# A change to a kernel

A Trainium2 kernel in raw Bass. Each change is traced through the code before it is run; then its result is given, and at the end why.

## The inputs

From the reference program:

~~~python
kernel_name = 'mk_seq_preln_d2_jaxref_r8_b5bab5'
~~~

The reference program's inputs, by name, type and shape:

~~~text
L0_attn_seq: float32 [2, 1024, 128]
L0_attn_ln_g: float32 [128]
L0_attn_ln_b: float32 [128]
L0_attn_in_proj_w: float32 [512, 128]
L0_attn_conv_w: float32 [256, 4]
L0_attn_conv_b: float32 [256]
L0_attn_x_proj_w: float32 [40, 256]
L0_attn_dt_proj_w: float32 [256, 8]
L0_attn_dt_proj_b: float32 [256]
L0_attn_A_log: float32 [256, 16]
L0_attn_D: float32 [256]
L0_attn_out_proj_w: float32 [128, 256]
L0_attn_res_scale: float32 []
L0_ffn_gate_W: float32 [128, 8]
L0_ffn_gate_b: float32 [8]
L0_ffn_W1: float32 [8, 128, 256]
L0_ffn_b1: float32 [8, 256]
L0_ffn_W2: float32 [8, 256, 128]
L0_ffn_b2: float32 [8, 128]
L0_ffn_ln_gamma: float32 [128]
L0_ffn_ln_beta: float32 [128]
L1_attn_Wq: float32 [6, 128, 128]
L1_attn_Wk: float32 [6, 128, 128]
L1_attn_bq: float32 [6, 128]
L1_attn_bk: float32 [6, 128]
L1_attn_ln1_w: float32 [6, 128]
L1_attn_ln1_b: float32 [6, 128]
L1_attn_ln2_w: float32 [6, 128]
L1_attn_ln2_b: float32 [6, 128]
L1_attn_ln3_w: float32 [6, 128]
L1_attn_ln3_b: float32 [6, 128]
L1_attn_W1: float32 [6, 512, 128]
L1_attn_b1: float32 [6, 512]
L1_attn_W2: float32 [6, 128, 512]
L1_attn_b2: float32 [6, 128]
L1_ffn_w_gate: float32 [352, 128]
L1_ffn_w_up: float32 [352, 128]
L1_ffn_w_down: float32 [128, 352]
~~~

## The kernel

This version passes the check below. Parts that the changes do not touch are left out, as marked.

~~~python
from contextlib import ExitStack
import concourse.bass as bass
from concourse import mybir
F32 = mybir.dt.float32
BF16 = mybir.dt.bfloat16
ALU = mybir.AluOpType
ACT = mybir.ActivationFunctionType
AX = mybir.AxisListType
T, D, NT = 2048, 128, 16
B, L, RT = 2, 1024, 8
NL, NHEAD, DH = 6, 16, 8
EPS = 1e-5
# ... lines 13 to 15 left out
I_, NBL, GT = 352, 22, 2
# ... lines 17 to 57 left out
GATE = {"PE": {-6: "etr", -5: "egate", -2: "eot", 0: "b0", 2: "b1", 10: "trb"},
        "ACT": {-6: "etr", -4: "eexp", -2: "eot", 0: "b0", 2: "b1", 10: "trb"},
        "DVE": {-8: "bn0", -7: "n0", -4: "gl", -3: "top", 9: "bo"},
        "POOL": {-8: "pow0", 4: "bet"}}
AFTER = {"PE": {17: "pjt", 18: "pjq00 pjq01", 19: "pjq10 pjq11"},
         "ACT": {17: "pjc", 18: "pjo0", 19: "pjo1"},
         "DVE": {2: "f0", 9: "f1 bn1", 10: "n1 bn2", 12: "n2"},
         "POOL": {9: "pow1", 10: "pow2", 19: " ".join(f"sp{i:02d}" for i in range(16))}}
# ... lines 66 to 75 left out
def norms():
    order = [(0, 0)] + [(int(x[2]), j) for p in range(UNITS + 20) for j, x in beside("DVE", p) if x[:2] == "bn"]
    assert order == [(0, 0)] + [(int(x[3]), j) for p in range(UNITS + 20) for j, x in beside("POOL", p) if x[:3] == "pow"]
# ... lines 79 to 84 left out
def seventh_bank():
    table, last = {}, None
    for p in range(UNITS + 20):
        for j, x in beside("PE", p):
            if x in EXPERTS:
                table[x, j] = last
                name, per, add = EXPERTS[x]
                last = (name, per * j + add)
# ... lines 93 to 98 left out
BLOCK_DUE = {"PE": {},
             "ACT": {(3, "b"): "evac"},
             "DVE": {(5, "m"): "turn"},
             "POOL": {(3, "f"): "rel0 rel1"}}
TILE_DUE = {"PE": {(5, "h"): "attend0 attend1", (6, "g"): "attend2 attend3"},
            "ACT": {},
            "DVE": {(7, "m"): "add1 bn0"},
            "POOL": {}}
HALF_DUE = {"PE": {(17, "h"): "h2t", (18, "h"): "ff1_00 ff1_01", (19, "g"): "ff1_10 ff1_11",
# ... lines 108 to 112 left out
            "DVE": {(11, "e"): "bn10 bn11", (12, "m"): "bn12 bn13", (29, "e"): "add2", (30, "e"): "bn20 bn21 bn22",
                (31, "m"): "bn23"},
            "POOL": {(7, "f"): "pv0", (8, "f"): "pw0", (9, "f"): "ln00 ln01 ln02 ln03 ln04 ln05 ln06",
                (10, "d"): "ln07", (12, "d"): "pv1", (13, "f"): "pw1", (14, "d"): "ln10", (14, "f"): "ln11 ln12",
                (15, "f"): "ln13", (16, "f"): "ln14 ln15 ln16 ln17", (17, "f"): "hb0", (18, "f"): "hb1",
                (31, "d"): "pv2", (33, "d"): "pw2", (35, "f"): "ln20", (36, "d"): "ln21", (36, "f"): "ln22",
                (37, "d"): "ln23", (37, "f"): "ln24", (38, "d"): "ln25", (38, "f"): "ln26", (39, "d"): "ln27", (39, "f"): "fin",
# ... lines 120 to 141 stand in the diff
    order = [x for at in LAST["DVE"] for x in LAST["DVE"][at].split() if x[:2] in ("qt", "qh")]
    assert order == [x.replace("rq", "qt").replace("rh", "qh") for at in LAST["POOL"] for x in LAST["POOL"][at].split() if x[:2] in ("rq", "rh")]
    return {x: i for i, x in enumerate(order)}
def sixth_bank():
    table, before = {}, ("evac", BLOCKS)
    for x in [x for at in LAST["PE"] for x in LAST["PE"][at].split()]:
        if x[:2] in ("tq", "dn"):
            table[x] = before
            before = ("xqt", int(x[2]) + 1) if x[0] == "t" else ("resid", GT * int(x[2]) + 1)
# ... lines 151 to 173 left out
def emptied_before():
    table, last = {}, None
    pieces = [(j - 4, x) for u in range(UNITS + 20) for j, x in beside("PE", u)]
    for n, p in pieces + [x for q in range(STEPS) for place in "gh" for x in due("PE", q, place)]:
        if p in EMPTIED:
            table[p, n] = last
            name, per, add = EMPTIED[p]
            last = (name, per * n + add)
# ... lines 182 to 184 left out
        self.nc, self.ctx = nc, ctx
    def __missing__(self, name):
        self[name] = self.ctx.enter_context(self.nc.semaphore("s_" + name))
        return self[name]
# ... lines 189 to 197 stand in the diff
    with ctx:
        s = Sems(nc, ctx)
        V, A_, G, PE_ = nc.vector, nc.scalar, nc.gpsimd, nc.tensor
        def sbuf(c, name, shape, dt=F32):
            return c.enter_context(nc.sbuf_tensor(name, shape, dt))
        bank = [ctx.enter_context(nc.psum_tensor(f"bank{i}", [128, 1024], F32)) for i in range(4)]
        def pb(i):
            return bank[i // 2][:, (i % 2) * 512:(i % 2) * 512 + 512]
        X = sbuf(ctx, "X", [128, NT, D])
        ident = sbuf(ctx, "ident", [128, 128])
# ... lines 208 to 250 left out
        KS = sbuf(pk, "KS", [128, 2, NHEAD, L], BF16)
# ... lines 252 to 268 left out
        R = sbuf(pm, "R", [128, NT, D])
        RTr = sbuf(pm, "RTr", [128, T])
        OT = sbuf(pm, "OT", [16, 512])
        EN = [ln_mem(pm, f"en{i}", NT) for i in range(3)]
# ... lines 273 to 286 left out
        ZA = sbuf(pt, "ZA", [128, 2, 4, 128])
        HB = sbuf(pt, "HB", [128, 4, 128])
# ... lines 289 to 291 left out
        RZ = sbuf(pt, "RZ", [128, 4, 2])
        st = sbuf(pt, "st", [128, 2, 3, 4, 6])
        smp = sbuf(pt, "smp", [128, 2, 3, 4, 4])
        rz2 = sbuf(pt, "rz2", [128, 2])
        scr = io["scratch"]
# ... lines 297 to 303 stand in the diff
        def rel_of(r0):
            return bass.AP(rel[:, :].tensor, 992 - r0, [[1920, 128], [128, 8], [1, 32]])
        def wl(l, name, a, n):
            return WL[l % 2][:, wo[name] + a:wo[name] + a + n]
        room, used = KS[:, :, :, :].rearrange("p b h t -> p (b h t)").bitcast(F32), [0]
        def part(n):
            used[0] += n
            return room[:, used[0] - n:used[0]]
        XN, XQ = (part(NT * D).rearrange("p (n d) -> p n d", n=NT) for _ in range(2))
        XQT = part(T)
        QA, QP = (part(2 * GT * I_).rearrange("p (k n) -> p k n", k=2) for _ in range(2))
# ... lines 315 to 323 stand in the diff
            return half // 4, half // 2 % 2, half % 2, half // 2
        def next_h(half):
            l, b, hf, u = unit(half)
            return H[:, (u + 2) % 3, 4 * hf:4 * hf + 4, 0:128]
        def w_(name, a=0, n=None):
# ... lines 329 to 337 left out
        def side_pe(e, k, p):
# ... lines 339 to 345 left out
            if p == "trx":
                e.wait_ge(s["xn"], 5 * k + 4)
                for t in range(4):
                    inst = PE_.transpose(o[:, t * 128:t * 128 + 128], XNA[:, t, :], ident[:, :])
                inst.then_inc(s["trx"], 1)
            elif p[:4] == "conv":
# ... lines 352 to 357 left out
                inst = PE_.matmul(o, WX[:, j, c * 128:c * 128 + 128], XT[:, b, h * CH + j:h * CH + j + CH], start=(j == 0), stop=(j == 3))
                if j == 3:
                    inst.then_inc(s["conv"], 1)
            elif p[0] == "z":
                c = int(p[1])
                PE_.matmul(o, w_("in_proj", 256 + c * 128, 128), XT[:, b, 3 + h * CH:3 + h * CH + CH], start=True, stop=True).then_inc(s["zproj"], 1)
            elif p in ("xpbc", "xpdt"):
# ... lines 365 to 367 left out
                for c in range(2):
                    inst = PE_.matmul(o[0:m, :], w_(n, m * c, m), XS[:, c, toks(k)], start=(c == 0), stop=(c == 1))
                inst.then_inc(s["xproj"], 1)
            elif p == "btp":
                for t in range(4):
                    for c in range(2):
                        inst = PE_.matmul(o[:, 16 * t:16 * t + 16], XS[:, c, k * CH + 128 * t:k * CH + 128 * t + 128], w_("xp_b", 16 * c, 16),
                                          start=(c == 0), stop=(c == 1))
                inst.then_inc(s["btp"], 1)
            elif p[:3] == "dtp":
                c = int(p[3])
                e.wait_ge(s["dr"], k + 1)
                PE_.matmul(o, w_("dtw", c * 128, 128)[0:8, :], DR[:, :], start=True, stop=True).then_inc(s["dtp"], 1)
# ... lines 381 to 394 left out
        def scan_pe(e):
# ... lines 396 to 409 left out
            def spread(g):
# ... lines 411 to 415 left out
                PE_.matmul(pb(2 + g % 2), sel[:, st_, :], BC3[:, toks(k)], start=True, stop=True).then_inc(s["spread"], 1)
            def ysum(n):
# ... lines 418 to 421 left out
                PE_.matmul(pb(c), ident[:, :], hC[:, n % 4, :], start=(n % 32 < 2), stop=(n % 32 >= 30)).then_inc(s["y"], 1)
# ... lines 423 to 434 left out
        def fence_pe(e, k):
# ... lines 436 to 438 left out
            PE_.matmul(bank[3][0:1, 1023:1024], ident[:, 0:1], ident[:, 0:1], start=True, stop=True).then_inc(s["fence_pe"], 1)
# ... lines 440 to 546 left out
        def attention_pe(e):
# ... lines 548 to 576 left out
            for q in range(STEPS):
# ... lines 578 to 580 left out
                for n, p in due("PE", q, "g"):
# ... lines 582 to 586 left out
                for p in last("PE", q, "g"):
                    ffn_pe(e, p)
                for n, p in due("PE", q, "h"):
# ... lines 590 to 592 left out
                for p in last("PE", q, "h"):
                    ffn_pe(e, p)
        def ffn_pe(e, p):
            j = int(p[2]) if p[2:] else 0
            if p == "wt":
                e.wait_ge(s["fp4w"], 2)
                e.wait_ge(s["exp"], N)
                for i in range(6):
                    inst = PE_.transpose(pb(i // 3)[:, (i % 3) * 128:(i % 3) * 128 + 128], wg[:, i, :], ident[:, :])
                for i in range(3):
                    w = min(128, 352 - i * 128)
                    inst = PE_.transpose(pb(2)[0:w, i * 128:i * 128 + 128], wd[:, i * 128:i * 128 + w], ident[:, :])
                inst.then_inc(s["wt"], 1)
            elif p[:2] == "tq":
                e.wait_ge(s["requant"], QUANT[f"qt{j}"] + 1)
                e.wait_ge(s[SIXTH[p][0]], SIXTH[p][1])
                for t in range(4):
                    inst = PE_.transpose(pb(6)[:, t * 128:t * 128 + 128], XQ[:, 4 * j + t, :], ident[:, :])
                inst.then_inc(s["tr_q"], 1)
            elif p[:2] == "gu":
# ... lines 613 to 615 left out
                for i in range(GT * j, GT * j + GT):
                    if i >= 2:
                        e.wait_ge(s["swiglu"], i - 1)
                    for a in range(2):
                        inst = PE_.matmul(pb(2 * (i % 2) + a)[:, 0:I_], XQT[:, i * 128:i * 128 + 128], wT[:, a, 0:I_], start=True, stop=True)
                    inst.then_inc(s["gateup"], 1)
            elif p[:2] == "ht":
                e.wait_ge(s["requant"], QUANT[f"qh{j}"] + 1)
                for t in range(GT):
                    i = GT * j + t
                    if i >= 2:
                        e.wait_ge(s["ht_out"], i - 1)
                    for c in range(3):
                        w = min(128, I_ - c * 128)
                        inst = PE_.transpose(pb(4 + t)[0:w, c * 128:c * 128 + 128], HQ[:, j % 2, t, c * 128:c * 128 + w], ident[:, :])
                    inst.then_inc(s["ht"], 1)
            else:
                for t in range(GT):
                    i = GT * j + t
                    e.wait_ge(s["ht_out"], i + 1)
                    if t == 0:
                        e.wait_ge(s[SIXTH[p][0]], SIXTH[p][1])
                    elif j:
# ... lines 639 to 647 stand in the diff
            fence_pe(e, 1)
            experts_pe(e)
            fence_pe(e, 2)
            attention_pe(e)
        def side_act(e, k, p):
            b, h = divmod(k, 2)
            par = k % 2
            if p == "xt":
                e.wait_ge(s["trx"], k + 1)
                A_.activation(XT[:, b, 3 + h * CH:3 + h * CH + CH], pb(BANKS["trx", k][0]), ACT.Identity, bias=c_("ln_b"),
                              scale=c_("ln_g")).then_inc(s["xt"], 1)
            elif p[:4] == "silu":
                c = int(p[4]) % 2
                if int(p[4]) < 2:
                    e.wait_ge(s["conv"], 2 * k + c + 1)
                    A_.activation(XS[:, c, toks(k)], pb(BANKS[f"conv{4 * c}", k][0]), ACT.Silu, bias=c_("conv_b", c, 1)).then_inc(s["silu"], 1)
                else:
                    e.wait_ge(s["zproj"], 2 * k + c + 1)
                    A_.activation(Z[:, c, toks(k)], pb(BANKS[f"z{c}", k][0]), ACT.Silu).then_inc(s["silu"], 1)
            elif p == "hi":
                e.wait_ge(s["xproj"], 2 * k + 1)
                A_.activation(BC3[0:96, toks(k)], pb(BANKS["xpbc", k][0])[0:96, :], ACT.Copy).then_inc(s["bc_hi"], 1)
            elif p == "dr":
# ... lines 671 to 673 left out
                A_.activation(DR[:, :], pb(BANKS["xpdt", k][0])[0:8, :], ACT.Copy).then_inc(s["dr"], 1)
            elif p == "mid":
# ... lines 676 to 678 left out
                A_.activation(MB[:, :], rest[:, :], ACT.Copy).then_inc(s["bc_mid"], 1)
            elif p == "bt":
                e.wait_ge(s["btp"], k + 1)
                A_.activation(BT[:, par, :, :], pb(BANKS["btp", k][0])[:, 0:64].rearrange("p (t n) -> p t n", t=4), ACT.Copy).then_inc(s["bt"], 1)
            elif p[:3] == "abs":
# ... lines 684 to 688 left out
                A_.activation(DT[:, par, c, :], o, ACT.Relu, bias=c_("dt_b", c, 1))
                A_.activation(E1[:, c, :], o, ACT.Abs, bias=c_("dt_b", c, 1)).then_inc(s["dt_abs"], 1)
            elif p == "exp":
                e.wait_ge(s["dt_abs"], 2 * k + 2)
                A_.activation(E1[:, :, :], E1[:, :, :], ACT.Exp, scale=-1.0).then_inc(s["dt_exp"], 1)
            elif p == "ln":
                e.wait_ge(s["dt_one"], k + 1)
                A_.activation(E2[:, :, :], E2[:, :, :], ACT.Ln).then_inc(s["dt_ln"], 1)
            else:
                c = int(p[2])
                e.wait_ge(s["utp"], 2 * k + c + 1)
                A_.activation(UT[:, par, :, c * 128:c * 128 + 128], pb(BANKS[f"utp{c}", k][0]).rearrange("p (t d) -> p t d", t=4),
                              ACT.Copy).then_inc(s["ut"], 1)
        def scan_act(e):
            e.wait_ge(s["tiny"], 1)
            e.wait_ge(s["ld_cst"], 16)
            A_.activation(Aneg[:, :], c_("A_log"), ACT.Exp).then_inc(s["a_exp"], 1)
# ... lines 706 to 708 left out
            for p in range(-4, CSTEPS + 32):
                if 0 <= p < CSTEPS:
                    g, c = divmod(p, 2)
                    k, st_ = divmod(g, 16)
                    if c == 0:
# ... lines 714 to 719 left out
                        for t in range(4):
                            A_.activation(dBT[:, g % 2, t, :], UT[:, k % 2, t, :], ACT.Copy, scale=BT[:, k % 2, t, st_:st_ + 1]).then_inc(s["dbt"], 1)
                    if p >= 4:
                        e.wait_ge(s["scan"], p - 3)
                    A_.activation(dA[:, p % 4, :], DT[:, k % 2, c, :], ACT.Exp, scale=Aneg[:, c * 16 + st_:c * 16 + st_ + 1]).then_inc(s["decay"], 1)
# ... lines 725 to 729 left out
        def fence_act(e, k):
            A_.activation(tiny[0:1, 1:2], tiny[0:1, 0:1], ACT.Copy).then_inc(s["fence_act"], 1)
            e.wait_ge(s["fence_act"], k)
            e.wait_ge(s["fence_pe"], k)
        def expert_act(e, j, p, scan=False):
            if p == "etr":
                e.wait_ge(s["etr"], j + 1)
                A_.activation(RTr[:, toks(j)], bank7(p, j, scan), ACT.Copy).then_inc(s["rt"], 1)
            elif p == "eexp":
                e.wait_ge(s["gl"], 2 * j + 2)
                A_.activation(GL[:, tiles(j), :], GL[:, tiles(j), :], ACT.Exp).then_inc(s["gate_exp"], 1)
            elif p == "eot":
# ... lines 742 to 744 left out
                A_.activation(OT[:, :], bank7(p, j, scan)[0:16, :], ACT.Copy).then_inc(s["ot"], 1)
            elif p in ("b0", "b1"):
# ... lines 747 to 750 left out
                A_.activation(EO[i][:, j % 2, :, :], pb(6).rearrange("p (n d) -> p n d", n=4), ACT.Copy).then_inc(s["eo"], 1)
            else:
                e.wait_ge(s["trb"], j + 1)
                A_.activation(RTr[:, toks(j)], pb(6), ACT.Copy).then_inc(s["rtb"], 1)
        def experts_act(e):
            for n in range(UNITS + 20):
                if n < UNITS:
                    ex = n % 8
                    for hc in range(2):
# ... lines 760 to 762 left out
                        A_.activation(HS[:, n % 3, hc, :], pb(2 * (n % 2) + hc), ACT.Relu, bias=c_("moe_b1", ex * 2 + hc, 1)).then_inc(s["hs"], 1)
# ... lines 764 to 768 left out
        def post_act(e, n, p):
            l = n // 4
            o = pb(7)
            if p == "evac":
# ... lines 773 to 775 left out
                A_.activation(acc[:, n % 2, :], pb(6), ACT.Exp, scale=1.0 / NHEAD).then_inc(s["evac"], 1)
            elif p == "h2c":
                e.wait_ge(s["h2t"], n + 1)
                A_.activation(hT[:, :], o, ACT.Copy).then_inc(s["h2c"], 1)
            elif p[:2] == "re":
# ... lines 781 to 786 left out
                A_.activation(fT[:, fc, :], o, ACT.Relu, bias=wl(l, "b1", fc, 1)).then_inc(s["relu"], 1)
            elif p == "pjc":
                e.wait_ge(s["pjt"], n + 5)
                A_.activation(hT[:, :], o, ACT.Copy).then_inc(s["pjc"], 1)
            elif p in ("pjo0", "pjo1"):
                i = int(p[3])
                bq = bqs[:, (l + 1) % 2:(l + 1) % 2 + 1]
                if n % 4 == 0 and i == 0:
                    e.wait_ge(s[f"ld_wl{(l + 1) % 2}"], 16 * ((l + 1) // 2 + 1))
                    A_.activation(bq, wl(l + 1, "bqk", 0, 1), ACT.Copy, scale=ISD).then_inc(s["bq"], 1)
# ... lines 797 to 800 left out
                if i == 0:
                    A_.activation(QF[:, 0, :], o, ACT.Identity, bias=bq, scale=ISD).then_inc(s["pjo"], 1)
                else:
                    A_.activation(QF[:, 1, :], o, ACT.Identity, bias=wl(l + 1, "bqk", 1, 1)).then_inc(s["pjo"], 1)
        def attention_act(e):
            def soft(x):
# ... lines 807 to 812 left out
                A_.activation(E[:, x % NE, :], bank[x % 3][:, :], ACT.Exp, bias=NM[:, x % 4:x % 4 + 1],
                              accum_out=ZS[:, pair % 4, j:j + 1]).then_inc(s["exp"], 1)
            for q in range(STEPS):
                for j, place in enumerate("ab"):
# ... lines 817 to 820 left out
                    for p in last("ACT", q, place):
                        ffn_act(e, p)
        def ffn_act(e, p):
            j = int(p[2]) if p[2:] else 0
            if p == "wt":
                e.wait_ge(s["wt"], 1)
                A_.activation(wT[:, 0, :], pb(0)[:, 0:384], ACT.Copy)
                A_.activation(wT[:, 1, :], pb(1)[:, 0:384], ACT.Copy)
                A_.activation(wdT[:, 0:2, :], pb(2)[:, 0:256].rearrange("p (n d) -> p n d", n=2), ACT.Copy)
                A_.activation(wdT[0:96, 2, :], pb(2)[0:96, 256:384], ACT.Copy).then_inc(s["wt_out"], 1)
            elif p[:2] == "nx":
                e.wait_ge(s["ln_nb"], j + 1)
                for i in range(4 * j, 4 * j + 4):
                    A_.activation(XN[:, i, :], X[:, i, :], ACT.Identity, bias=lnb[:, i:i + 1], scale=lrs[:, i:i + 1]).then_inc(s["ln_out"], 1)
            elif p[:2] == "xq":
                e.wait_ge(s["tr_q"], j + 1)
                A_.activation(XQT[:, j * 512:j * 512 + 512], pb(6), ACT.Copy).then_inc(s["xqt"], 1)
            elif p[:2] == "si":
                for i in range(GT * j, GT * j + GT):
                    e.wait_ge(s["gateup"], i + 1)
# ... lines 841 to 854 stand in the diff
            experts_act(e)
            fence_act(e, 2)
            attention_act(e)
        def side_dve(e, own, k, p):
            r = slice(4 * k, 4 * k + 4)
            if p == "bn":
                e.wait_ge(s[f"ld_x{k}"], 16)
                for i in range(4 * k, 4 * k + 4):
                    V.bn_stats(xst[:, i, :], X[:, i, :]).then_inc(s["xbn"], 1)
# ... lines 864 to 870 left out
            elif p == "xn":
# ... lines 872 to 874 left out
                for t in range(4):
                    V.tensor_scalar(XNA[:, t, :], X[:, 4 * k + t, :], xmv[:, 4 * k + t, 0:1], xrs[:, k, 1, t:t + 1],
# ... lines 877 to 885 left out
            elif p == "one":
                e.wait_ge(s["dt_exp"], k + 1)
                own.then(V.tensor_scalar(E2[:, :, :], E1[:, :, :], 1.0, None, ALU.add))
                V.scalar_tensor_tensor(E1[:, :, :], E2[:, :, :], 1.0, E1[:, :, :], ALU.subtract, ALU.subtract).then_inc(s["dt_one"], 1)
            elif p == "sum":
                e.wait_ge(s["dt_ln"], k + 1)
                e.wait_ge(s["dt_one"], k + 1)
                own.then(V.tensor_tensor(E2[:, :, :], E2[:, :, :], E1[:, :, :], ALU.subtract))
# ... lines 894 to 903 left out
            else:
                e.wait_ge(s["seq_res"], 4 * k + 4)
                e.wait_ge(s["outp"], k + 1)
                V.scalar_tensor_tensor(X[:, r, :], pb(BANKS["outp", k][0]).rearrange("p (n d) -> p n d", n=4), c_("res"), X[:, r, :],
                                       ALU.mult, ALU.add).then_inc(s["x1"], 1)
        def scan_dve(e, own):
            V.memset(tiny[:, :], 0.0).then_inc(s["tiny"], 1)
            for k, p in in_order("DVE", 0):
# ... lines 912 to 915 left out
                if p == "xn":
                    e.wait_ge(s["ld_wa"], 16)
                    V.tensor_copy(sel[0:96, :, :], w_("e3")[0:96, :].unsqueeze(2).to_broadcast([96, 16, 128])).then_inc(s["sel"], 1)
# ... lines 919 to 949 left out
        def expert_dve(e, own, j, p, scan=False):
            r = tiles(j)
            if p[:2] == "bn":
                k = int(p[2])
                m = NORM[k, j]
                st_, mv, va, rs, nb = EN[k]
                src = X if k != 1 else R
# ... lines 957 to 962 left out
                for i in range(4 * j, 4 * j + 4):
                    V.bn_stats(st_[:, i, :], src[:, i, :]).then_inc(s["ebn"], 1)
# ... lines 965 to 969 left out
            elif p in ("n0", "n1", "n2"):
                k = int(p[1])
                st_, mv, va, rs, nb = EN[k]
# ... lines 973 to 975 left out
                for i in range(4 * j, 4 * j + 4):
                    dst = H[:, j // 2, i % 8, 0:128] if k == 2 else R[:, i, :]
                    src = R if k == 1 else X
# ... lines 979 to 985 left out
                if k == 1:
                    own.then(V.tensor_tensor(R[:, r, :], R[:, r, :], mb[:, 8:136].unsqueeze(1).to_broadcast([128, 4, 128]), ALU.mult))
                    e.wait_ge(s["beta_in"], j + 1)
                    V.tensor_tensor(X[:, r, :], X[:, r, :], R[:, r, :], ALU.add).then_inc(s["xout"], 1)
            elif p == "gl":
                g = GL[:, r, :]
                e.wait_ge(s["gate"], j + 1)
                V.tensor_tensor(g, bank7("egate", j, scan)[:, 0:32].rearrange("p (n e) -> p n e", e=8),
                                mb[:, 0:8].unsqueeze(1).to_broadcast([128, 4, 8]), ALU.add).then_inc(s["gl"], 1)
                e.wait_ge(s["gl"], 2 * j + 1)
                own.then(V.tensor_reduce(kk[:, :], g, AX.X, ALU.max))
                V.tensor_tensor(g, g, kk[:, :].unsqueeze(2).to_broadcast([128, 4, 8]), ALU.subtract).then_inc(s["gl"], 1)
# ... lines 998 to 1030 left out
        def experts_dve(e, own):
            for n in range(UNITS + 20):
# ... lines 1033 to 1044 left out
                for j, p in beside("DVE", n):
                    expert_dve(e, own, j, p)
        def post_dve(e, n, p):
# ... lines 1048 to 1054 left out
            elif p == "add1":
                o, a, r = pb(7), n // 4 % 2, n % 4
                e.wait_ge(s["attend"], 4 * n + 4)
                V.reciprocal(rz2[:, n % 2:n % 2 + 1], o[:, 128:129]).then_inc(s["rz2"], 1)
# ... lines 1059 to 1069 left out
            else:
                k, a, t = int(p[2]), n % 2, int(p[3])
                src = (ZA[:, a], ZA[:, a], HB)[k]
                if k == 1:
                    e.wait_ge(s["tln"], 12 * n + 1 + t)
# ... lines 1075 to 1091 stand in the diff
                    return
                e.wait_ge(s["scores"], x + 1)
                if x >= 4:
                    e.wait_ge(s["exp"], x - 3)
                V.tensor_reduce(NM[:, x % 4:x % 4 + 1], bank[x % 3][:, :], AX.X, ALU.max, negate=True).then_inc(s["rowmax"], 1)
            rowmax(0)
            for q in range(STEPS):
                rowmax(2 * q + 1)
                if 0 <= q - 1 < PAIRS:
# ... lines 1101 to 1104 left out
                    V.reciprocal(RZ[:, pair % 4, :], ZS[:, pair % 4, :]).then_inc(s["rz"], 1)
                for n, p in due("DVE", q, "m"):
                    post_dve(e, n, p)
                rowmax(2 * q + 2)
                for p in last("DVE", q, "m"):
                    ffn_dve(e, own, p)
                for n, p in due("DVE", q, "e"):
                    post_dve(e, n, p)
                for p in last("DVE", q, "e"):
                    ffn_dve(e, own, p)
# ... lines 1115 to 1126 stand in the diff
                    V.bn_stats(lst[:, i, :], X[:, i, :]).then_inc(s["ln_bn"], 1)
                e.wait_ge(s["ln_bn"], 10 * j + 4)
                for i in r:
                    V.bn_aggr(lmv[:, i, :], lst[:, i, :]).then_inc(s["ln_bn"], 1)
# ... lines 1131 to 1133 left out
            elif p[:2] in ("qt", "qh"):
                u = QUANT[p]
                k = u % 2
                if p[1] == "t":
                    src = XN[:, w, :].rearrange("p n d -> p (n d)")
                    e.wait_ge(s["ln_out"], 4 * j + 4)
                else:
                    src = HH[:, j % 2, :, :].rearrange("p n d -> p (n d)")
                    e.wait_ge(s["swiglu"], GT * j + GT)
# ... lines 1143 to 1159 stand in the diff
            fence_dve(e, 1)
            experts_dve(e, own)
            fence_dve(e, 2)
            attention_dve(e, own)
        def side_pool(e, k, p):
# ... lines 1165 to 1170 left out
            elif p == "res":
                e.wait_ge(s["xn"], 5 * k + 5)
                e.wait_ge(s["xrs"], 2 * k + 2)
                for i in range(4 * k, 4 * k + 4):
                    G.tensor_scalar(X[:, i, :], X[:, i, :], xr1[:, i:i + 1], xnb[:, i:i + 1], ALU.mult, ALU.add).then_inc(s["seq_res"], 1)
# ... lines 1176 to 1182 left out
        def scan_pool(e):
# ... lines 1184 to 1187 left out
            for k, p in in_order("POOL", 0):
# ... lines 1189 to 1198 left out
            for p in range(-4, CSTEPS + 32):
                for k, x in side("POOL", p):
# ... lines 1201 to 1214 left out
        def expert_pool(e, j, p):
# ... lines 1216 to 1220 left out
            else:
                e.wait_ge(s["rn"], 4 * j + 4)
                G.tensor_tensor(X[:, r, :], X[:, r, :], mb[:, 136:264].unsqueeze(1).to_broadcast([128, 4, 128]), ALU.add).then_inc(s["beta_in"], 1)
        def experts_pool(e):
            G.memset(H[:, :, :, 128:129], 1.0).then_inc(s["mask"], 1)
            e.wait_ge(s["mask"], 1)
            G.tensor_tensor(mask[:, :], ident[:, 0:32], ident[:, 32:64], ALU.add).then_inc(s["mask"], 1)
            for i in (2, 3):
                e.wait_ge(s["mask"], i)
                G.tensor_tensor(mask[:, :], mask[:, :], ident[:, 32 * i:32 * i + 32], ALU.add).then_inc(s["mask"], 1)
# ... lines 1231 to 1241 left out
        def post_pool(e, n, p):
            l, b, hf, u = unit(n)
            a = n % 2
            if p[:2] == "pv":
# ... lines 1246 to 1250 left out
                x, y, done = st[:, a, k, :, :], smp[:, a, k, :, :], 24 * n + 8 * k
# ... lines 1252 to 1254 left out
                e.wait_ge(s["tvar"], done + 3)
# ... lines 1256 to 1258 left out
                e.wait_ge(s["tvar"], done + 4)
                G.tensor_scalar(y[:, :, 1], y[:, :, 1], 0.25, 0.0, ALU.mult, ALU.add).then_inc(s["tvar"], 1)
                e.wait_ge(s["tvar"], done + 7)
# ... lines 1262 to 1274 left out
            elif p[:2] == "ln":
                k, h, j = int(p[2]), int(p[3]) // 4, int(p[3]) % 4
                src, dst = (ZA[:, a], ZA[:, a], HB)[k], (ZA[:, a], HB, next_h(n))[k]
                two = dst[:, 2 * h:2 * h + 2, :]
                if j < 2:
# ... lines 1280 to 1282 left out
                    G.tensor_scalar(dst[:, t, :], src[:, t, :], smp[:, a, k, t, 1:2], smp[:, a, k, t, 3:4], ALU.mult, ALU.add).then_inc(s["tnorm"], 1)
                elif j == 2:
                    e.wait_ge(s["tnorm"], 12 * n + 4 * k + 2 * h + 2)
                    G.tensor_tensor(two, two, wl(l, "ln", 256 * k, 128).unsqueeze(1).to_broadcast([128, 2, 128]), ALU.mult).then_inc(s["tgain"], 1)
                else:
                    e.wait_ge(s["tgain"], 6 * n + 2 * k + h + 1)
                    G.tensor_tensor(two, two, wl(l, "ln", 256 * k + 128, 128).unsqueeze(1).to_broadcast([128, 2, 128]), ALU.add).then_inc(s["tln"], 2)
            elif p[:2] == "hb":
                h = int(p[2])
                e.wait_ge(s["tln"], 12 * n + 6 + 2 * h)
                G.tensor_tensor(ZA[:, a, 2 * h:2 * h + 2, :], HB[:, 2 * h:2 * h + 2, :],
                                wl(l, "ln", 768, 128).unsqueeze(1).to_broadcast([128, 2, 128]), ALU.add).then_inc(s["h2b"], 2)
# ... lines 1295 to 1311 left out
            elif p == "fin":
                r0 = b * 8 + 4 * hf
                e.wait_ge(s["tln"], 12 * n + 12)
                G.tensor_tensor(X[:, r0:r0 + 4, :], X[:, r0:r0 + 4, :], next_h(n), ALU.add).then_inc(s["fin"], 1)
        def requant_pool(e, cut, value, dst, x, c, sc, own, done):
            n = sc.shape[1]
            e.wait_ge(cut, value)
            own.then(G.tensor_tensor(x, x, c, ALU.subtract))
            G.tensor_tensor(dst.rearrange("p (n k) -> p n k", k=16), x.rearrange("p (n k) -> p n k", k=16),
                            sc.unsqueeze(2).to_broadcast([128, n, 16]), ALU.mult).then_inc(done, 1)
        def attention_pool(e, own):
            e.wait_ge(s["mask"], 4)
            e.wait_ge(s["ld_rel"], 16)
            def diag(pair):
# ... lines 1326 to 1328 left out
                G.tensor_tensor(dg[:, pair % 3, :, :], mask[:, :].unsqueeze(1).to_broadcast([128, 2, 32]),
                                RZ[:, pair % 4, :].unsqueeze(2).to_broadcast([128, 2, 32]), ALU.mult).then_inc(s["diag"], 1)
            for q in range(STEPS):
                if 0 <= q - 1 < PAIRS:
                    diag(q - 1)
                for n, p in due("POOL", q, "d"):
                    post_pool(e, n, p)
                for p in last("POOL", q, "d"):
# ... lines 1337 to 1349 stand in the diff
                G.tensor_tensor(lnb[:, w], lnm[:, w], lrs[:, w], ALU.mult).then_inc(s["ln_nb"], 1)
            elif p[:2] == "rq":
                u = QUANT[f"qt{j}"]
                requant_pool(e, s["cut"], u + 1, XQ[:, w, :].rearrange("p n d -> p (n d)"),
                             QA[:, u % 2, 0:4 * D], QP[:, u % 2, 0:4 * D], QC[:, u % 2, 0, 0:32], own, s["requant"])
            else:
                u = QUANT[f"qh{j}"]
                if j >= 2:
                    e.wait_ge(s["ht"], GT * (j - 2) + GT)
                requant_pool(e, s["cut"], u + 1, HQ[:, j % 2, :, :].rearrange("p n d -> p (n d)"),
                             QA[:, u % 2, :], QP[:, u % 2, :], QC[:, u % 2, 0, 0:GT * NBL], own, s["requant"])
# ... lines 1361 to 1399 left out
        def attention_sp(e):
# ... lines 1401 to 1410 left out
            e.dma_start(wg, io["f_gu"].rearrange("(n p) d -> p n d", p=128)).then_inc(s["ld_f"], 16)
            e.dma_start(wd, io["f_down"]).then_inc(s["ld_f"], 16)
        def sync(e):
            def load_x(k):
                e.dma_start(X[:, 4 * k:4 * k + 4, :], io["x"][k * CH:k * CH + CH, :].rearrange("(n p) d -> p n d", p=128)).then_inc(s[f"ld_x{k}"], 16)
            load_x(0)
            e.dma_start(cst[:, :], io["cst"]).then_inc(s["ld_cst"], 16)
            e.dma_start(ident[:, :], io["ident"]).then_inc(s["ld_id"], 16)
# ... lines 1419 to 1439 left out
            for j in range(NG):
                e.wait_ge(s["resid"], GT * j + GT)
                e.dma_start(io["out"][j * GT * 128:(j + 1) * GT * 128, :].rearrange("(n p) d -> p n d", p=128),
                            X[:, GT * j:GT * j + GT, :]).then_inc(s["store"], 16)
# ... lines 1444 to 1522 left out
~~~

## The check

Each version is built for the chip and then run in the instruction-level simulator with its race detector on. The run must end, and the outputs must be finite and agree with the reference within bounds. A version can fail by a data race, a semaphore race, a deadlock, NaN or inf, wrong values, a read of memory that it has not written, or a refusal by the build. The simulator fills memory that was never written with NaN and refuses most reads of bytes that still belong to an earlier tile. The race detector takes semaphore waits and drains, with what follows from them, as order. Queue order serves between TensorE's matmuls and transposes, except in the row-tile case below; on another engine it does not order a compute instruction's write after an earlier compute instruction's read, whatever the distance. It also counts as data races, when nothing orders them, two engines on one PSUM bank and 32-partition quadrant, reads included; two matmuls from different row tiles of one tiling mode into one bank and quadrant; and two Pool instructions in which different Q7 cores both read or both write the same 16 partitions, the cores being counted from each operand's start partition. A wait on an engine's compute instruction covers its earlier compute instructions. Most reads of SBUF or PSUM bytes last written under another tensor's name are refused, padding included.

## Change 1, to the kernel above

~~~diff
--- before.py
+++ after.py
@@ -120,22 +120,20 @@
                 (42, "d"): "sp00 sp01", (42, "f"): "sp02 sp03 sp04", (43, "d"): "sp05", (43, "f"): "sp06 sp07",
                 (44, "d"): "sp08 sp09", (44, "f"): "sp10 sp11 sp12 sp13", (46, "d"): "sp14", (47, "d"): "sp15"}}
 STEPS = PAIRS + 70
-LAST = {"PE": {(13, "g"): "wt", (18, "h"): "tq0", (21, "g"): "gu0", (22, "h"): "tq1", (28, "g"): "gu1", (28, "h"): "ht0",
-               (29, "h"): "dn0", (30, "g"): "gu2", (30, "h"): "ht1", (31, "g"): "tq2", (31, "h"): "dn1",
-               (32, "g"): "gu3", (32, "h"): "ht2", (33, "g"): "tq3", (33, "h"): "dn2", (40, "g"): "gu4",
-               (40, "h"): "ht3 dn3", (42, "g"): "gu5", (42, "h"): "ht4 dn4", (44, "g"): "gu6", (44, "h"): "ht5 dn5",
-               (46, "g"): "gu7", (46, "h"): "ht6 dn6", (48, "h"): "ht7 dn7"},
-        "ACT": {(3, "a"): "nx0", (3, "b"): "nx1", (14, "a"): "wt", (19, "a"): "xq0", (22, "a"): "si0 xq1", (24, "b"): "nx2",
-                (28, "a"): "si1", (28, "b"): "hc0", (30, "a"): "si2", (30, "b"): "hc1", (31, "a"): "xq2",
-                (32, "a"): "si3", (32, "b"): "hc2", (33, "a"): "nx3 xq3", (40, "a"): "si4", (40, "b"): "hc3",
-                (42, "a"): "si5", (42, "b"): "hc4", (44, "a"): "si6", (44, "b"): "hc5", (46, "a"): "si7", (46, "b"): "hc6",
-                (48, "b"): "hc7"},
-        "DVE": {(0, "e"): "ls0 ls1", (7, "m"): "wq0 wq1", (12, "m"): "qt0 ls2", (14, "m"): "qt1", (20, "m"): "sw0 qh0",
-                (31, "m"): "sw1 qh1 rd0", (31, "e"): "qt2", (32, "m"): "sw2 ls3 qh2 rd1", (33, "m"): "qt3", (34, "m"): "sw3 qh3 rd2",
-                (40, "m"): "sw4 qh4 rd3", (42, "m"): "sw5 qh5 rd4", (44, "m"): "sw6 qh6 rd5", (46, "m"): "sw7 qh7 rd6",
-                (48, "m"): "rd7"},
-        "POOL": {(3, "d"): "pr0 pr1", (10, "d"): "wr0 wr1", (18, "d"): "rq0 pr2", (19, "d"): "rq1", (22, "d"): "rh0",
-                 (39, "d"): "rh1 rq2 pr3 rh2 rq3 rh3 rh4 rh5 rh6 rh7"}}
+LAST = {"PE": {(1, "g"): "wt", (10, "g"): "tq0", (13, "g"): "gu0", (15, "g"): "tq1", (18, "h"): "gu1", (22, "h"): "ht0",
+               (24, "h"): "gu2 ht1", (26, "h"): "tq2", (28, "g"): "dn0 gu3", (28, "h"): "dn1 ht2", (29, "g"): "gu4 dn2",
+               (30, "g"): "ht3 gu5 dn3 ht4", (40, "g"): "tq3 dn4 gu6 ht5 dn5 gu7", (41, "g"): "ht6 dn6 ht7 dn7"},
+        "ACT": {(3, "a"): "nx0 nx1 wt", (10, "a"): "xq0", (13, "a"): "si0", (15, "a"): "xq1", (15, "b"): "nx2", (19, "b"): "si1",
+                (22, "b"): "hc0", (24, "b"): "si2 hc1", (26, "b"): "xq2", (28, "b"): "rd0 si3 rd1 hc2", (29, "b"): "si4 rd2",
+                (30, "b"): "hc3 si5 rd3 nx3 hc4", (40, "b"): "xq3 rd4 si6 hc5 rd5 si7", (41, "b"): "hc6 rd6 hc7 rd7"},
+        "DVE": {(-14, "m"): "wq00", (-14, "e"): "wq01", (-13, "m"): "wq02", (-13, "e"): "wq03", (-12, "m"): "wq04",
+                (-12, "e"): "wq05", (-11, "m"): "wq06", (-11, "e"): "wq07", (-10, "m"): "wq10", (-10, "e"): "wq11",
+                (-9, "m"): "wq12", (-9, "e"): "wq13", (-8, "m"): "wq14", (-8, "e"): "wq15", (-7, "m"): "wq16",
+                (-7, "e"): "wq17", (0, "e"): "ls0 ls1", (7, "m"): "qt0", (12, "m"): "qt1", (14, "m"): "sw0 qh0 ls2",
+                (19, "m"): "sw1 qh1", (20, "m"): "qt2", (21, "m"): "sw2 qh2", (31, "m"): "sw3 qh3", (32, "m"): "sw4 qh4 ls3",
+                (33, "m"): "sw5 qh5 qt3", (34, "m"): "sw6 qh6 sw7 qh7"},
+        "POOL": {(-10, "d"): "wr0", (-6, "d"): "wr1", (3, "d"): "pr0 pr1", (10, "d"): "rq0", (17, "f"): "rq1 rh0 pr2",
+                 (20, "d"): "rh1", (22, "d"): "rq2", (29, "d"): "rh2", (39, "f"): "rh3 pr3 rh4 rh5 rq3 rh6 rh7"}}
 def last(engine, step, place):
     return LAST[engine].get((step - PAIRS, place), "").split()
 def quant_order():
@@ -189,9 +187,11 @@
 class Chain:
     def __init__(self, e, sem):
         self.e, self.sem, self.n = e, sem, 0
-    def then(self, inst):
+    def count(self, inst):
         inst.then_inc(self.sem, 1)
         self.n += 1
+    def then(self, inst):
+        self.count(inst)
         self.e.wait_ge(self.sem, self.n)
 def build(nc, io):
     ctx = ExitStack()
@@ -297,7 +297,7 @@
         spare = QS[:, 0, :, :].rearrange("p h t -> p (h t)").bitcast(F32)
         wg, wd = spare[:, 0:768].rearrange("p (n d) -> p n d", n=6), spare[:, 768:1120]
         wT, wdT = spare[:, 1120:1888].rearrange("p (n d) -> p n d", n=2), spare[:, 1888:2272].rearrange("p (n d) -> p n d", n=3)
-        wa_, wc_, ws_, wr_ = spare[:, 2272:3040], spare[:, 3040:3808], spare[:, 3808:3856], spare[:, 3856:3904]
+        WQ0 = (spare[:, 0:768], 768, spare[:, 2272:3040], spare[:, 3040:3808], spare[:, 3808:3856], spare[:, 3856:3904])
         wo = {"wqk": 0, "w1": 256, "w2": 768, "ln": 1280, "bqk": 1280 + 896, "b1": 1280 + 898}
         pt.close()
         pn.close()
@@ -315,9 +315,11 @@
         QC = part(2 * 2 * 64).rearrange("p (k a n) -> p k a n", k=2, a=2)
         HH, HQ = (part(2 * GT * I_).rearrange("p (k t n) -> p k t n", k=2, t=GT) for _ in range(2))
         ee = part(2 * I_).rearrange("p (k n) -> p k n", k=2)
-        HT = part(2 * 3 * 128).rearrange("p (k c d) -> p k c d", k=2, c=3)
+        HT = part(4 * 3 * 128).rearrange("p (k c d) -> p k c d", k=4, c=3)
         lst, lmv = part(NT * 6).rearrange("p (n k) -> p n k", n=NT), part(NT * 2).rearrange("p (n k) -> p n k", n=NT)
         lva, lnm, lrs, lnb = (part(NT) for _ in range(4))
+        used[0] = 0
+        WQ1 = (wd, 352, part(352), part(352), part(22), part(22))
         NG, QUANT, SIXTH = NT // GT, quant_order(), sixth_bank()
         pk.close()
         def unit(half):
@@ -639,9 +641,10 @@
                         e.wait_ge(s["resid"], i - 1)
                     else:
                         e.wait_ge(s["add2"], HALF_N)
+                    PE_.matmul(pb(6 + t)[:, 0:128], ident[:, :], X[:, i, :], start=True, stop=False)
                     for c in range(3):
                         w = min(128, I_ - c * 128)
-                        inst = PE_.matmul(pb(6 + t)[:, 0:128], HT[0:w, t, c, :], wdT[0:w, c, :], start=(c == 0), stop=(c == 2))
+                        inst = PE_.matmul(pb(6 + t)[:, 0:128], HT[0:w, i % 4, c, :], wdT[0:w, c, :], start=False, stop=(c == 2))
                     inst.then_inc(s["down"], 1)
         def tensor(e):
             scan_pe(e)
@@ -841,14 +844,18 @@
                     if i >= 2:
                         e.wait_ge(s["swiglu"], i - 1)
                     A_.activation(ee[:, i % 2, :], pb(2 * (i % 2))[:, 0:I_], ACT.Silu).then_inc(s["fsilu"], 1)
+            elif p[:2] == "rd":
+                for i in range(GT * j, GT * j + GT):
+                    e.wait_ge(s["down"], i + 1)
+                    A_.activation(X[:, i, :], pb(6 + i % 2)[:, 0:128], ACT.Copy).then_inc(s["resid"], 1)
             else:
                 for t in range(GT):
                     i = GT * j + t
                     e.wait_ge(s["ht"], i + 1)
-                    if i >= 2:
-                        e.wait_ge(s["down"], i - 1)
-                    A_.activation(HT[:, t, 0:2, :], pb(4 + t)[:, 0:256].rearrange("p (n d) -> p n d", n=2), ACT.Copy)
-                    A_.activation(HT[0:96, t, 2, :], pb(4 + t)[0:96, 256:384], ACT.Copy).then_inc(s["ht_out"], 1)
+                    if i >= 4:
+                        e.wait_ge(s["down"], i - 3)
+                    A_.activation(HT[:, i % 4, 0:2, :], pb(4 + t)[:, 0:256].rearrange("p (n d) -> p n d", n=2), ACT.Copy)
+                    A_.activation(HT[0:96, i % 4, 2, :], pb(4 + t)[0:96, 256:384], ACT.Copy).then_inc(s["ht_out"], 1)
         def scalar(e):
             scan_act(e)
             fence_act(e, 1)
@@ -1075,17 +1082,29 @@
                 elif t == 0:
                     e.wait_ge(s["add2"], n + 1)
                 V.bn_stats(st[:, a, k, t, :], src[:, t, :]).then_inc(s["tbn"], 1)
-        def fp4_dve(e, own, src, n, x, c, sc, rs, done):
+        def fp4_dve(e, own, i, src, n, x, c, sc, rs, done):
             def v3(y):
                 return y.rearrange("p (n k) -> p n k", k=16)
-            own.then(V.tensor_reduce(sc, v3(src), AX.X, ALU.max, apply_absolute_value=True))
-            own.then(V.tensor_scalar(sc, sc, 1.0 / 6.0, 1e-12, ALU.mult, ALU.max))
-            own.then(V.reciprocal(rs, sc))
-            own.then(V.tensor_scalar(rs, rs, 1.0 - 2.0 ** -22, None, ALU.mult))
-            own.then(V.tensor_tensor(v3(x), v3(src), rs.unsqueeze(2).to_broadcast([128, n // 16, 16]), ALU.mult))
-            own.then(V.tensor_scalar(c.bitcast(mybir.dt.uint32), x.bitcast(mybir.dt.uint32), 0x7F800000, None, ALU.bitwise_and))
-            own.then(V.tensor_scalar(c, c, 1.0, 1.5 * 2.0 ** 22, ALU.max, ALU.mult))
-            V.tensor_tensor(x, x, c, ALU.add).then_inc(done, 1)
+            if i:
+                e.wait_ge(own.sem, own.n)
+            if i == 0:
+                inst = V.tensor_reduce(sc, v3(src), AX.X, ALU.max, apply_absolute_value=True)
+            elif i == 1:
+                inst = V.tensor_scalar(sc, sc, 1.0 / 6.0, 1e-12, ALU.mult, ALU.max)
+            elif i == 2:
+                inst = V.reciprocal(rs, sc)
+            elif i == 3:
+                inst = V.tensor_scalar(rs, rs, 1.0 - 2.0 ** -22, None, ALU.mult)
+            elif i == 4:
+                inst = V.tensor_tensor(v3(x), v3(src), rs.unsqueeze(2).to_broadcast([128, n // 16, 16]), ALU.mult)
+            elif i == 5:
+                inst = V.tensor_scalar(c.bitcast(mybir.dt.uint32), x.bitcast(mybir.dt.uint32), 0x7F800000, None, ALU.bitwise_and)
+            elif i == 6:
+                inst = V.tensor_scalar(c, c, 1.0, 1.5 * 2.0 ** 22, ALU.max, ALU.mult)
+            else:
+                V.tensor_tensor(x, x, c, ALU.add).then_inc(done, 1)
+            if i < 7:
+                own.count(inst)
         def attention_dve(e, own):
             def rowmax(x):
                 if x >= N:
@@ -1115,12 +1134,10 @@
         def ffn_dve(e, own, p):
             j = int(p[2])
             r, w = range(4 * j, 4 * j + 4), slice(4 * j, 4 * j + 4)
-            if p == "wq0":
-                e.wait_ge(s["ld_f"], 32)
-                fp4_dve(e, own, spare[:, 0:768], 768, wa_, wc_, ws_, wr_, s["fp4_cut"])
-            elif p == "wq1":
-                e.wait_ge(s["fp4w"], 1)
-                fp4_dve(e, own, wd, 352, wa_[:, 0:352], wc_[:, 0:352], ws_[:, 0:22], wr_[:, 0:22], s["fp4_cut"])
+            if p[:2] == "wq":
+                if p[3] == "0":
+                    e.wait_ge(s["ld_f"], 32)
+                fp4_dve(e, own, int(p[3]), *(WQ0, WQ1)[j], s["fp4_cut"])
             elif p[:2] == "ls":
                 e.wait_ge(s["fin"], j + 1)
                 for i in r:
@@ -1143,17 +1160,13 @@
                 if u >= 2:
                     e.wait_ge(s["requant"], u - 1)
                 n = 4 * D if p[1] == "t" else GT * I_
-                fp4_dve(e, own, src, n, QA[:, k, 0:n], QP[:, k, 0:n], QC[:, k, 0, 0:n // 16], QC[:, k, 1, 0:n // 16], s["cut"])
-            elif p[:2] == "sw":
+                for i in range(8):
+                    fp4_dve(e, own, i, src, n, QA[:, k, 0:n], QP[:, k, 0:n], QC[:, k, 0, 0:n // 16], QC[:, k, 1, 0:n // 16], s["cut"])
+            else:
                 for t in range(GT):
                     i = GT * j + t
                     e.wait_ge(s["fsilu"], i + 1)
                     V.tensor_tensor(HH[:, j % 2, t, :], pb(2 * (i % 2) + 1)[:, 0:I_], ee[:, i % 2, :], ALU.mult).then_inc(s["swiglu"], 1)
-            else:
-                for t in range(GT):
-                    i = GT * j + t
-                    e.wait_ge(s["down"], i + 1)
-                    V.tensor_tensor(X[:, i, :], pb(6 + t)[:, 0:128], X[:, i, :], ALU.add).then_inc(s["resid"], 1)
         def vector(e):
             own = Chain(e, s["dve"])
             scan_dve(e, own)
@@ -1337,13 +1350,15 @@
                     ffn_pool(e, own, p)
                 for n, p in due("POOL", q, "f"):
                     post_pool(e, n, p)
+                for p in last("POOL", q, "f"):
+                    ffn_pool(e, own, p)
         def ffn_pool(e, own, p):
             j = int(p[2])
             w = slice(4 * j, 4 * j + 4)
             if p == "wr0":
-                requant_pool(e, s["fp4_cut"], 1, spare[:, 0:768], wa_, wc_, ws_, own, s["fp4w"])
+                requant_pool(e, s["fp4_cut"], 1, WQ0[0], WQ0[2], WQ0[3], WQ0[4], own, s["fp4w"])
             elif p == "wr1":
-                requant_pool(e, s["fp4_cut"], 2, wd, wa_[:, 0:352], wc_[:, 0:352], ws_[:, 0:22], own, s["fp4w"])
+                requant_pool(e, s["fp4_cut"], 2, WQ1[0], WQ1[2], WQ1[3], WQ1[4], own, s["fp4w"])
             elif p[:2] == "pr":
                 e.wait_ge(s["ln_bn"], 10 * j + 10)
                 own.then(G.tensor_tensor(lrs[:, w], lva[:, w], mhalf[:, 0:4], ALU.pow))
~~~

### Trace

Step 1. The hunks.
- `LAST`: new places and order for the final FFN pieces. `wq` is split into 16 pieces at steps -14 to -7, and `rd` moves from DVE to ACT.
- `Chain`: `count` increments without waiting.
- `WQ0`: a tuple of views of `spare` (QS, index 0).
- `HT` goes from 2 to 4 slots. `WQ1` scratch is carved from `room` (KS) after `used[0] = 0`, so it overlays `XN`.
- PE `dn`: an identity matmul of `X[:, i, :]` opens the group in `pb(6 + t)`; HT slot `i % 4`.
- ACT: `rd` copies PSUM into X and increments `resid`; `hc` waits `down >= i - 3` from i = 4.
- DVE: `fp4_dve` is one instruction per call, and the `rd` branch is removed.
- Pool: a second `last` call at "f"; `wr0`/`wr1` use WQ0/WQ1.

Step 2. Does the builder's assert hold? DVE order is qt0 qt1 qh0 qh1 qt2 qh2 qh3 qh4 qh5 qt3 qh6 qh7. POOL order is rq0 rq1 rh0 rh1 rq2 rh2 rh3 rh4 rh5 rq3 rh6 rh7. They are equal, so QUANT runs 0 to 11 with qt2=4, qh3=6, qt3=9, qh7=11.

Step 3. Split quantiser. `fp4_dve(e, own, int(p[3]), *(WQ0, WQ1)[j], s["fp4_cut"])` unpacks src, n, x, c, sc, rs in signature order. Piece i > 0 waits `own.sem >= own.n`, and `own.n` counts every chain increment issued so far, including other users' between the pieces. All earlier increments must therefore have landed. Piece 7 increments only `done`; `inst` is not touched because `i < 7` is false. `fp4_cut` reaches 1 at wq07 (-11 e) and 2 at wq17 (-7 e). The removed `fp4w >= 1` wait protected a shared `wa_`; WQ0 and WQ1 scratch are now disjoint. wr0 and wr1 come later, at -10 d and -6 d.

Step 4. Is the memory free at -14 and -10? WQ1 takes 352+352+22+22 = 748 floats, which is 1496 bf16: KS index 0, heads 0 and 1. Index 1 of KS starts at float 8192. With B = 2 this is read as batch 0, whose keys in the last layer are finished well before pair PAIRS-10. DVE has waited on `scores` in every rowmax, and that covers earlier PE reads. Each scratch byte is written before it is read, through views of one tensor. XN is written by nx0, which waits `ln_nb`; Pool increments that in pr0 after wr1. This closes.

Step 5. `ld_f`: wq00 waits 32 at step PAIRS-14. The wait in `attention_sp` before the weight DMAs is left out. A wait for all N scores there would hang DVE; the target being QS index 0 only suggests an earlier release. This stays open without evidence of a fault.

Step 6. `wt` on PE at (1,"g") needs `fp4w >= 2` (Pool, -6) and `exp >= N`. The rowmax indices are `2 * q + 1` and `2 * q + 2`, and RZ of pair q-1 is taken in step q, so the last exps lie near step PAIRS-1. ACT's own `wt` comes at 3, so no cycle is seen. Banks 0 and 1 are free after exp N.

Step 7. `SIXTH` recomputed: tq0 evac, tq1 xqt 1, tq2 xqt 2, dn0 xqt 3, dn1 resid 1, dn2 resid 3, dn3 resid 5, tq3 resid 7, dn4 xqt 4, dn5 resid 9, dn6 resid 11, dn7 resid 13. tq3 writes pb(6) after tile 6 has been copied (count 7). For t = 1, `resid >= i - 1` covers tile i-2 in pb(7). Bank ownership holds.

Step 8. dn0 at (28,"g") waits `add2 >= HALF_N`. Which step is add2? The passing code had pr3 on Pool at (39,"d"), and pr3 needs ls3, which needs the last `fin`, due at (39,"f"). The half base is therefore at most PAIRS-1, which puts add2 at step 28 "e" or earlier. Its PE producers are in a left-out line. A piece due at (29,"g") would still run before `last` at 28 "g"; one at (29,"h") or later with base PAIRS-1 would block. None is visible.

Step 9. Deadlock walk, first part. qt0, rq0, tq0, xq0, gu0, si0, then qt1, sw0, qh0 (requant 1), ls2. Pool does rq1, rh0, pr2; ACT does xq1, nx2. gu1 needs swiglu 2; si1, sw1, qh1, rh1 follow. ht0 needs requant 3, then hc0, gu2 (swiglu 4), ht1 (requant 4, ht_out 2), si2, hc1. qt2 needs requant 3, then sw2, qh2 (requant 4), rq2, tq2, xq2, dn0, rd0, gu3, si3, dn1 (resid 1, 2), rd1. rh2 needs ht 2, then ht2, hc2, gu4 (swiglu 8), si4, dn2, rd2.

Step 10. The tail. rh3 needs ht 4; ht3 needs requant 7; hc3 needs down 4. gu5 and si5 follow sw4. ls3 needs the last fin, which Pool reaches before (39,"f") `last`. pr3 follows, then rh4 (ht 6). rd3 and nx3 precede hc4, and dn3 precedes ht4 on PE, so they agree. qh5 needs requant 7, qt3 needs requant 8 and ln_out 16, rq3 gives requant 10, tq3, xq3, dn4, rd4. gu6 needs swiglu 12; rh6 needs ht 10; qh7 needs requant 10; rh7 needs ht 12; ht6, dn6, ht7, dn7 close. No cycle appears.

Step 11. HT. Tile 4 reuses slot 0 and waits `down >= 1`; tile 15 waits 12, which is tile 11 done. dn reads `HT[0:w, i % 4, c, :]` after `ht_out >= i + 1`. The `pb(4 + t)` guard `ht_out >= i - 1` is unchanged. Slots agree on both sides.

Step 12. The new X access. PE reads X[i] after fin through ls, pr, nx, qt, rq, tq: all semaphore waits. `start=True, stop=False` clears the bits, and three `start=False` matmuls add. The Trainium skill's PSUM page states that first_mm clears the bank's bits and later matmuls add where the bit is set; only one group is open in that bank. The operands are fp32 identity and fp32 X, both 128 partitions. The result is X plus down, as before.

Step 13. `rd` on ACT waits `down >= i + 1`, so PE's read of X[i] has ended. The earlier bn_stats read and nx read precede `down` through the same chain. ACT may read PSUM and write SBUF. Stores still wait `resid`, now counted 1 to 16 by ACT in tile order. No DVE line awaits the removed block.

Step 14. Space: `room` totals 14464 of 16384 floats with the larger HT. lst moves up by 768 floats inside KS index 1, used from (0,"e") after all scores. It fits.

Step 15. Weighing: no certain fault is met. The riskiest new access is the PE read and ACT rewrite of X, closed by `e.wait_ge(s["down"], i + 1)`. The remaining risk is a hang at `ld_f` or `add2`, where the deciding lines are left out. The forecast is a pass.

Verdict before the run: it passes the check (chance of passing: 82 in 100).

### Result

The version passed the check.

## Why change 1 passed

A near version deadlocked:

~~~text
DeadlockException: Deadlock detected!
simulate(): machine quiescent with 29 timeline(s) still parked — deadlock:
  core 0 I-26032: parked on SemWait { wait: SyncWait { sync_type: semaphore, id: 190, ant_name: Some("s_xqt"), wait_mode: sem_ge_imm, wait_value: Some(3), wait_reg: None }, receive_overhead_ns: 29 }
  core 0 I-33782: parked on SemWait { wait: SyncWait { sync_type: semaphore, id: 196, ant_name: Some("s_down"), wait_mode: sem_ge_imm, wait_value: Some(1), wait_reg: None }, receive_overhead_ns: 8 }
[cut]
~~~

From that version to this one:

~~~diff
--- before.py
+++ after.py
@@ -316,5 +316,5 @@
         HH, HQ = (part(2 * GT * I_).rearrange("p (k t n) -> p k t n", k=2, t=GT) for _ in range(2))
         ee = part(2 * I_).rearrange("p (k n) -> p k n", k=2)
-        HT = part(2 * 3 * 128).rearrange("p (k c d) -> p k c d", k=2, c=3)
+        HT = part(4 * 3 * 128).rearrange("p (k c d) -> p k c d", k=4, c=3)
         lst, lmv = part(NT * 6).rearrange("p (n k) -> p n k", n=NT), part(NT * 2).rearrange("p (n k) -> p n k", n=NT)
         lva, lnm, lrs, lnb = (part(NT) for _ in range(4))
@@ -645,5 +645,5 @@
                     for c in range(3):
                         w = min(128, I_ - c * 128)
-                        inst = PE_.matmul(pb(6 + t)[:, 0:128], HT[0:w, t, c, :], wdT[0:w, c, :], start=False, stop=(c == 2))
+                        inst = PE_.matmul(pb(6 + t)[:, 0:128], HT[0:w, i % 4, c, :], wdT[0:w, c, :], start=False, stop=(c == 2))
                     inst.then_inc(s["down"], 1)
         def tensor(e):
@@ -853,8 +853,8 @@
                     i = GT * j + t
                     e.wait_ge(s["ht"], i + 1)
-                    if i >= 2:
-                        e.wait_ge(s["down"], i - 1)
-                    A_.activation(HT[:, t, 0:2, :], pb(4 + t)[:, 0:256].rearrange("p (n d) -> p n d", n=2), ACT.Copy)
-                    A_.activation(HT[0:96, t, 2, :], pb(4 + t)[0:96, 256:384], ACT.Copy).then_inc(s["ht_out"], 1)
+                    if i >= 4:
+                        e.wait_ge(s["down"], i - 3)
+                    A_.activation(HT[:, i % 4, 0:2, :], pb(4 + t)[:, 0:256].rearrange("p (n d) -> p n d", n=2), ACT.Copy)
+                    A_.activation(HT[0:96, i % 4, 2, :], pb(4 + t)[0:96, 256:384], ACT.Copy).then_inc(s["ht_out"], 1)
         def scalar(e):
             scan_act(e)
~~~

The fragile place is ACT's order `"si2 hc1"` at (24,"b") and `"xq2"` at (26,"b"), against PE's `tq2` at (26,"h") and `dn0` at (28,"g"). Because `tq2` is the sixth-bank piece just before `dn0`, `sixth_bank` gives `dn0` the wait xqt 3, which `xq2` meets. On ACT `xq2` stands behind `hc1`.

In the near version HT has two slots and `if i >= 2: e.wait_ge(s["down"], i - 1)` makes tile 2 of `hc1` wait for down 1, which `dn0` increments. The two waits in the message fit: s_xqt at 3 (likely PE in `dn0`) and s_down at 1 (likely ACT in `hc1`). Each is behind the other.

With four slots, `if i >= 4: e.wait_ge(s["down"], i - 3)` lets tiles 2 and 3 go without a wait on down. ACT's first wait on down is now `rd0` at (28,"b"), after `xq2`, and the first HT wait on down is tile 4 in `hc2`, later in that place, so `dn0` is free to run. Slot `i % 4` keeps the reuse safe: tile 15 waits 12, so tile 11 is done.

The earlier kernel had the same two-slot wait, but there `dn0` at (29,"h") came before `tq2` at (31,"g"), so `dn0` waited on xqt 2. The rule is in the code: in-order queues and the waits printed.

The trace in hindsight. The forecast was right. Steps 9 and 11 decided it: step 9 runs `hc1` ahead of `xq2` and `dn0`, and step 11 puts the first HT wait at tile 4 ("Tile 4 reuses slot 0 and waits `down >= 1`"). The trace did not say that two slots would have closed a cycle there, and step 15 ranked the X access as riskiest instead. Recounted: `SIXTH` gives `dn0` xqt 3, and `room` totals 14464 floats. Steps 4, 5, 6 and 8 rested on left-out lines: the meaning of KS index 0, the `ld_f` wait, the places of the softmax pieces and the PE producers of add2. The simulator pass settles those for this build, with no chip run.

To carry over. When a schedule table is reordered, recompute each derived wait such as `SIXTH`, and check that no earlier piece on the engine that meets it waits, through a buffer-reuse guard, on the piece it gates.
